# A change to a kernel

A Trainium2 kernel in Tile. Each change is traced through the code before it is run; then its result is given, and at the end why.

## The inputs

From the reference program:

~~~python
kernel_name = 'mk_seq_preln_d1_jaxref_r4_48d2ce'
~~~

The reference program's inputs, by name, type and shape:

~~~text
L0_attn_x: float32 [4, 2048, 256]
L0_attn_ln_w: float32 [256]
L0_attn_ln_b: float32 [256]
L0_attn_W_in: float32 [256, 1024]
L0_attn_conv_w: float32 [512, 1, 4]
L0_attn_conv_b: float32 [512]
L0_attn_W_xproj: float32 [512, 144]
L0_attn_W_dt: float32 [16, 512]
L0_attn_b_dt: float32 [512]
L0_attn_A_log: float32 [512, 64]
L0_attn_D: float32 [512]
L0_attn_W_out: float32 [512, 256]
L0_ffn_w_gate: int32 [768, 256]
L0_ffn_w_up: int32 [768, 256]
L0_ffn_w_down: int32 [256, 768]
~~~

## The kernel

This version passes the check below. Parts that the changes do not touch are left out, as marked.

~~~python
import numpy as np
from collections import deque
from contextlib import ExitStack
import concourse.bass as bass
import concourse.tile as tile
import concourse.bacc as _bacc
from concourse import mybir
from concourse.bass_utils import run_bass_kernel_spmd
from concourse.masks import make_identity
from concourse._compat import with_exitstack
F32 = mybir.dt.float32
BF16 = mybir.dt.bfloat16
I32 = mybir.dt.int32
AF = mybir.ActivationFunctionType
ALU = mybir.AluOpType
PSUM = bass.MemoryType.PSUM
DRAM = bass.MemoryType.DRAM
P = 128
T = 512
DM = 256
DI = 512
NS = 64
HID = 768
EPS = 1e-5
NRING = 3
NA = 4
NPS = 4
EXP_LN = "natural_log_exp_and_others"
LAT = {"PE": 195, "ACT": 137, "DVE": 150, "POOL": 150, "SP": 0, ("ACT", "PE"): 190, ("DVE", "DVE"): 130}
SLOPE = 15.0
LEAD = 200.0
LAG = -300.0
C_PACE = 1.3
CIN = 4
AHEAD = 2000.0
TICK = 10240 / 3
WARM = 3060
KEEP = 4000
D_SPAN = (8, 244)
MUL_MARGIN = 0
MUL_LEAD = 600.0
W_STEP = 10
E_SPAN = (140, 200)
SPARE = {}
WINDOW = 0
def lag(src, dst):
    return LAT.get((src, dst), 0.0 if src == dst else LAT[src])
class Buf:
    __slots__ = ("tag", "left", "t", "slot", "turn", "view")
    def __init__(self, tag, turn, view):
        self.tag, self.turn, self.view = tag, turn, view
        self.left, self.t, self.slot = 0, None, None
class Part(tuple):
    def __new__(cls, b, i, view):
        p = super().__new__(cls, (b, i))
        p.view = view
        return p
    @property
    def t(self):
        return self.view(self[0].t.rearrange("p a t -> p (a t)"))
class Op:
    __slots__ = ("eng", "cost", "fn", "step", "bufs", "wait", "succ", "est", "end", "idx", "kind", "key", "then", "cols")
class Planner:
    def __init__(self, phys, ordered, alias):
        self.phys, self.alias = phys, alias
        self.free = {k: [(0.0, None, i) for i in range(len(v))] for k, v in phys.items()}
        self.turns, self.next, self.taken = {}, {}, set()
        self.ordered = ordered
        self.writer, self.readers = {}, {}
        self.ops = []
        self.kind = "S"
    def buf(self, tag):
        tag, view = self.alias.get(tag, (tag, None))
        t = tag if tag in self.ordered else tag + self.kind
        b = Buf(tag, self.turns.get(t, 0), view)
        self.turns[t] = b.turn + 1
        return b
    def op(self, eng, cost, fn, r=(), w=(), alloc=(), step=0.0, after=(), cols=0):
        o = Op()
        o.cols = cols
        o.eng, o.cost, o.fn, o.step, o.kind = eng, cost, fn, step, self.kind
        o.succ, o.est, o.end, o.idx, o.key = [], 0.0, None, len(self.ops), None
        deps = set()
        bufs = []
        for k in tuple(r) + tuple(w) + tuple(alloc):
            b = k
            while isinstance(b, tuple):
                b = b[0]
            if isinstance(b, Buf) and b not in bufs:
                bufs.append(b)
                b.left += 1
        o.bufs = bufs
        for k in r:
            if k in self.writer:
                deps.add(self.writer[k])
        for k in w:
            if k in self.writer:
                deps.add(self.writer[k])
            deps.update(self.readers.get(k, ()))
        for k in r:
            self.readers.setdefault(k, []).append(o)
        for k in w:
            self.writer[k] = o
            self.readers[k] = []
        deps.discard(o)
        o.then = []
        o.wait = len(deps) + len(after)
        for d in after:
            d.then.append(o)
        for d in deps:
            d.succ.append(o)
        self.ops.append(o)
        return o
    def allocatable(self, o, kind_limit):
# ... lines 115 to 130 left out
    def commit(self, o, start, end):
        for b in o.bufs:
            if b.t is None:
                f = self.free[b.tag]
                f.sort(key=lambda x: x[0])
                b.slot = f.pop(0)[2]
                b.t = self.phys[b.tag][b.slot]
                if b.view:
                    b.t = b.view(b.t)
                if b.tag in self.ordered or o.kind == "D":
                    self.taken.add((b.tag, b.turn))
                    n = self.next.get(b.tag, 0)
                    while (b.tag, n) in self.taken:
                        n += 1
                    self.next[b.tag] = n
        o.end = end
        for b in o.bufs:
            b.left -= 1
            if not b.left:
                self.free[b.tag].append((end, o.eng, b.slot))
        for s in o.succ:
            s.est = max(s.est, end + lag(o.eng, s.eng))
            s.wait -= 1
            if not s.wait:
                self.ready[s.eng].append(s)
        for s in o.then:
            s.est = max(s.est, start)
            s.wait -= 1
            if not s.wait:
                self.ready[s.eng].append(s)
    def run(self, mul):
        clock = {e: 0.0 for e in ("PE", "ACT", "DVE", "POOL", "SP")}
        busy = dict(clock)
        wire = 0.0
        cols, recent = {}, deque()
        cur = 0
        self.ready = {e: [] for e in list(clock) + ["MUL"]}
        for o in self.ops:
            if not o.wait:
                self.ready[o.eng].append(o)
        left = len(self.ops)
        def bias(o):
            if o.kind == "S":
                return 0.0
            return max(LAG, min(LEAD, SLOPE * (o.step - cur)))
        while left:
            best = None
            for e, now in clock.items():
                pick = None
                for o in self.ready[e]:
# ... lines 181 to 184 left out
                    if e == "SP" and o.kind == "S":
                        t = max(t, wire - AHEAD)
                    sc = (t + bias(o), o.idx)
                    if pick is None or sc < pick[0]:
                        pick = (sc, t, [o])
                if e in ("POOL", "DVE") and self.ready["MUL"]:
                    m = min(self.ready["MUL"], key=lambda o: o.idx)
                    if e == "POOL":
                        ms = sorted(
                            (o for o in self.ready["MUL"] if o.key[0] == m.key[0]), key=lambda o: o.idx
                        )
                        sc = 0.0
                    else:
                        ms = [m]
                        sc = max(LAG, min(MUL_LEAD, SLOPE * (m.step - MUL_MARGIN - cur)))
                    t = max(now, max(o.est for o in ms))
                    sc = (t + sc, m.idx)
                    if pick is None or sc < pick[0]:
                        pick = (sc, t, ms)
# ... lines 204 to 208 left out
                cost = 147 + 1077 * len(os) if e == "POOL" else 602
                mul(e, os)
                clock[e] = end = t + cost
                busy[e] += cost
                for o in os:
                    self.ready["MUL"].remove(o)
                    o.eng = e
                    self.commit(o, t, end)
                left -= len(os)
                continue
            o = os[0]
            self.ready[e].remove(o)
            cost, times = o.cost, 1
            if e == "PE":
                i = int(t / TICK)
                if cols.get(i - 1, 0) < WARM:
                    cost *= 2
                n = o.cols or o.cost * 2.4
                while recent and recent[0][0] < t - TICK:
                    recent.popleft()
                if o.key == "decay" and sum(c for _, c in recent) < KEEP:
                    times = 2
                    cost *= 2
                    n *= 2
                recent.append((t + cost, n))
                i = int((t + cost) / TICK)
                cols[i] = cols.get(i, 0) + n
            if e == "SP":
                clock[e] = t + 625
                wire = max(wire, t + 1275) + o.cost
                end = wire + 985
                busy[e] += o.cost
            else:
                clock[e] = end = t + cost
                busy[e] += cost
            if o.key == "scan":
                cur += 1
            self.commit(o, t, end)
            for _ in range(times):
                o.fn()
            left -= 1
        return clock, busy
def layout_constants():
    sel = np.zeros((128, 16, 128), np.float32)
    for s in range(3):
        for d in range(2):
            for p in range(16):
                sel[s * 32 + d * 16 + p, p, d * 64 : (d + 1) * 64] = 1.0
    ext = np.zeros((128, 4, 3, 16), np.float32)
    perm = np.zeros((128, 128), np.float32)
    for cg in range(4):
        for i in range(2):
            for t in range(8):
                for d in range(2):
                    c = d * 8 + cg * 2 + i
                    ext[cg * 32 + i * 16 + 2 * t + d, t // 2, 2 * (t % 2), c] = 1.0
                    perm[(t // 2) * 32 + (t % 2) * 16 + c, d * 64 + (cg * 2 + i) * 8 + t] = 1.0
    return sel, ext, perm
@with_exitstack
def mamba_ffn_kernel(
    ctx: ExitStack,
    tc: tile.TileContext,
    x, ln_w, ln_b, W_in, conv_w, conv_b, W_xproj, W_dt, b_dt, A_log, Dp, W_out,
    w_gate, w_up, w_down, sel, ext, perm, out,
):
    nc = tc.nc
    B, L, _ = x.shape
    NQ = L // T
    ctx.enter_context(tc.manual_schedule())
    cp = ctx.enter_context(tc.tile_pool(name="cp", bufs=1))
    pp = ctx.enter_context(tc.tile_pool(name="pp", bufs=1, space=PSUM))
    dr = ctx.enter_context(tc.tile_pool(name="dr", bufs=1, space=DRAM))
    def tiles(tag, n, shape, dt=F32, pool=cp):
        return [pool.tile(shape, dt, tag="%s%d" % (tag, i), name="%s%d" % (tag, i)) for i in range(n)]
    phys = {
        "ring": tiles("ring", NRING, [P, 16, T]),
        "stk": tiles("stk", 2, [P, T], BF16),
        "w8": tiles("w8", 1, [P, 4, T]),
        "w4": tiles("w4", 4, [P, 2, T]),
        "w2": tiles("w2", 3, [P, T]),
        "pk": tiles("pk", 1, [P, 2, T], BF16),
        "xi": tiles("xi", 2, [P, T + 3]),
        "b2": tiles("b2", 2, [P, T]),
        "yl": tiles("yl", 2, [P, T]),
        "mm": tiles("mm", 1, [P, 8, 16, 8]),
        "yt": tiles("yt", 3, [P, 8, P]),
        "s4": tiles("s4", 8, [P, 4]),
        "mv": tiles("mv", 2, [P, 4, 2]),
        "bst": tiles("bst", 4, [P, 6]),
        "a": tiles("a", NA, [P, T], F32, pp),
        "ps": tiles("ps", NPS, [P, T], F32, pp),
    }
    pl = Planner(phys, set(phys) - {"ps"}, {})
    op, buf = pl.op, pl.buf
    nc.scalar.preload_act_table_set(EXP_LN)
    def const(tag, shape, dt=F32):
        return cp.tile(shape, dt, tag=tag, name=tag)
    ident = const("ident", [P, P])
    make_identity(nc, ident)
    win = const("win", [P, 2, 2 * DI])
    wxp = const("wxp", [P, 2, 3, 16])
    wbc = const("wbc", [P, 4, 128])
    wdt = const("wdt", [P, DI])
    wout = const("wout", [P, 4, DM])
    cw = const("cw", [P, 4, 4])
    cb = const("cb", [P, 4])
    bdt = const("bdt", [P, 4])
    dd = const("dd", [P, 4])
    lnw = const("lnw", [P, 2])
    lnb = const("lnb", [P, 2])
    selb = const("selb", [P, 16, P], BF16)
    exs = const("exs", [P, 4, 3, 16])
    prm = const("prm", [P, P])
    a2 = const("a2", [P, 2, P])
    a2f = a2.rearrange("p j n -> p (j n)")
    wgu = const("wgu", [P, 2, 2 * HID])
    wd = const("wd", [P, 6, DM])
    cz = const("cz", [P, 32, 3, 16])
    carry = const("carry", [P, 256])
    ctail = const("ctail", [P, 4, 3])
    nc.gpsimd.memset(wxp.rearrange("p a b c -> p (a b c)"), 0.0)
    nc.gpsimd.memset(wdt, 0.0)
    for t in phys["stk"]:
        nc.gpsimd.memset(t, 0.0)
    nc.gpsimd.memset(cz.rearrange("p a b c -> p (a b c)"), 0.0)
    def dve(n=T, ptr=False, fast=False):
        return 69 + n * (0.52 if fast else 1.0417) + (61 if ptr else 0)
    def act(n=T, psum=False, ptr=0):
        return n * 0.834 + (51 if psum else 93) + 93 * ptr
    def load(dst, src, nbytes, r=(), w=(), **k):
        return op("SP", nbytes / 360.0, lambda: nc.sync.dma_start(dst(), src), r, w, **k)
    def store(dst, src, nbytes, r=(), w=(), **k):
        return op("SP", nbytes / 360.0, lambda: nc.sync.dma_start(dst, src()), r, w, **k)
    def tok(t):
        return t.t.rearrange("p a t -> p (a t)").rearrange("p (s c) -> p s c", s=4)
    def halves(t):
        return [(t, 0), (t, 1)]
    def job(pieces, reads, ev, alloc=()):
        ps = buf("ps")
        for i, (cost, f) in enumerate(pieces):
            op("PE", cost, lambda f=f: f(ps.t), reads, [ps], alloc=alloc if i == 0 else ())
        ev(ps)
    def tiny(out, a, x, b, op0, op1, sl=slice(0, 4)):
        def f():
            nc.vector.scalar_tensor_tensor(
                out.t[:, sl], a.t[:, sl], x, b.t[:, sl, 1] if b.tag == "mv" else b.t[:, sl], op0, op1
            )
        op("DVE", 77, f, [a, b], [out])
    def inverse_root(ve, rs, t, sl=slice(0, 4)):
        op("ACT", 100, lambda: nc.scalar.activation(rs.t[:, sl], ve.t[:, sl], AF.Ln), [ve], [rs])
        op("ACT", 100, lambda: nc.scalar.activation(rs.t[:, sl], rs.t[:, sl], AF.Exp, scale=-0.5), [rs], [rs])
        tiny(t, rs, 1.0, rs, ALU.mult, ALU.mult, sl)
        tiny(t, t, -0.5, ve, ALU.mult, ALU.mult, sl)
        tiny(rs, t, 1.5, rs, ALU.add, ALU.mult, sl)
    def layer_norm_twice(src):
        rs, nm, mv, ve, t = layer_norm(src)
        r2 = buf("s4")
        tiny(t, rs, 1.0, rs, ALU.mult, ALU.mult)
        tiny(ve, t, 1.0, mv, ALU.mult, ALU.mult)
        op("DVE", 77, lambda: nc.vector.tensor_scalar(ve.t, ve.t, EPS, None, ALU.add), [ve], [ve])
        inverse_root(ve, r2, t)
        tiny(t, nm, 1.0, r2, ALU.mult, ALU.mult)
        tiny(r2, r2, 1.0, rs, ALU.mult, ALU.mult)
        op("DVE", 77, lambda: nc.vector.tensor_scalar(rs.t, rs.t, 1.0, None, ALU.add), [rs], [rs])
        return (rs, nm), (r2, t)
    def framed(t, b):
        return t[:, b // 2, b % 2 : b % 2 + 2, :].rearrange("p a c -> p (a c)")
    def layer_norm(src, blocks=range(4)):
        sl = slice(blocks[0], blocks[-1] + 1)
        mv, ve, rs, t, nm = buf("mv"), buf("s4"), buf("s4"), buf("s4"), buf("s4")
        def stats(s):
            st = buf("bst")
            op("DVE", 335, lambda: nc.vector.bn_stats(st.t, tok(src)[:, s, :]), [(src, s // 2)], [st])
            op("DVE", 77, lambda: nc.vector.bn_aggr(mv.t[:, s, :], st.t), [st], [mv])
        for s in blocks:
            stats(s)
        op("DVE", 77, lambda: nc.vector.tensor_scalar(ve.t[:, sl], mv.t[:, sl, 1], EPS, None, ALU.add), [mv], [ve])
        inverse_root(ve, rs, t, sl)
        op(
            "DVE", 77,
            lambda: nc.vector.scalar_tensor_tensor(nm.t[:, sl], mv.t[:, sl, 0], -1.0, rs.t[:, sl], ALU.mult, ALU.mult),
            [mv, rs], [nm],
        )
        return rs, nm, mv, ve, t
    def normalise(dst, src, sc, blocks=range(4)):
        rs, nm = sc[0:2]
        def one(s):
            op(
                "ACT", act(DM, ptr=2),
                lambda: nc.scalar.activation(
                    tok(dst)[:, s, :], tok(src)[:, s, :], AF.Identity,
                    bias=nm.t[:, s : s + 1], scale=rs.t[:, s : s + 1],
                ),
                [(src, s // 2), rs, nm], [(dst, s // 2)],
            )
        for s in blocks:
            one(s)
    def transposes(src, c, ev, blocks=range(4)):
        def one(s):
            return (
                110,
                lambda ps: nc.tensor.transpose(
                    ps[:, (s - blocks[0]) * P : (s - blocks[0] + 1) * P], tok(src)[:, s, c * P : (c + 1) * P], ident
                ),
            )
        job([one(s) for s in blocks], [(src, h) for h in sorted({s // 2 for s in blocks})], ev)
    def project(w, o, xT, ev, wk_=()):
        def one(c):
            return (
                860,
                lambda ps: nc.tensor.matmul(
                    ps, w[:, c, o : o + P], xT.t[:, c, :], start=(c == 0), stop=(c == 1)
                ),
            )
        job([one(c) for c in range(2)], [(xT, 0), (xT, 1)] + list(wk_), ev)
    R = 3
    rsum = [dr.tile([P, 4, DM], F32, tag="rsum%d" % i, name="rsum%d" % i) for i in range(R)]
    szd = [dr.tile([P, 4, T], F32, tag="szd%d" % i, name="szd%d" % i) for i in range(R)]
    qd = [dr.tile([P, 4, T], F32, tag="qd%d" % i, name="qd%d" % i) for i in range(R)]
    csc = [dr.tile([64, T], F32, tag="csc%d" % i, name="csc%d" % i) for i in range(R)]
    d0s = [dr.tile([2, 256], F32, tag="d0s%d" % i, name="d0s%d" % i) for i in range(R)]
    dusc = [
        [dr.tile([2, P, T], F32, tag="dusc%d_%d" % (i, h), name="dusc%d_%d" % (i, h)) for h in range(2)]
        for i in range(R)
    ]
    dsc = [
        [dr.tile([3, 2, P, T], BF16, tag="dsc%d_%d" % (i, h), name="dsc%d_%d" % (i, h)) for h in range(2)]
        for i in range(R)
    ]
    def part(b, i, n):
        return Part(b, i, lambda f: f[:, i * DM : i * DM + n])
# ... lines 440 to 468 left out
    def sel_cast(h, st):
        op(
            "DVE", dve(fast=True),
            lambda: nc.vector.tensor_copy(selb.rearrange("k p m -> k (p m)")[:, h * T : (h + 1) * T], st.t),
            [st], [("selb", h)],
        )
    def decay_rates(al):
# ... lines 476 to 483 left out
        )
        def one(j):
            return (
                110,
                lambda ps: nc.tensor.transpose(ps[:, j * P : (j + 1) * P], al2.t[:, j * P : (j + 1) * P], ident),
            )
        def ev(ps):
            op("ACT", act(256, True), lambda: nc.scalar.activation(a2f, ps.t[:, 0:256], AF.Exp), [ps], ["a2"])
        job([one(j) for j in range(2)], [al2], ev)
        op("DVE", dve(256, fast=True), lambda: nc.vector.tensor_scalar(a2f, a2f, -1.0, None, ALU.mult), ["a2"], ["a2"])
    def ffn_weights():
        raw = [part(stage, i, DM) for i in range(18)]
        def fetch(m, h):
            i = m * 6 + h * 3
            if m < 2:
                src = (w_gate, w_up)[m][h * 3 * P : (h + 1) * 3 * P, :].rearrange("(k p) n -> p k n", p=P)
            else:
                src = w_down[h * P : (h + 1) * P, :].rearrange("p (k n) -> p k n", k=3)
            dst = part(stage, i, 3 * DM)
            load(
                lambda: dst.t.bitcast(I32).rearrange("p (k n) -> p k n", k=3), src, 393216, w=raw[i : i + 3]
            )
        def one(i):
            m, k = i // 6, i % 6
            if m < 2:
                dst = wgu[:, :, m * HID + k * P : m * HID + (k + 1) * P]
            else:
                dst = wd[:, (k % 3) * 2 : (k % 3) * 2 + 2, (k // 3) * P : (k // 3 + 1) * P]
            key = raw[i]
            op(
                "DVE", dve(DM, fast=True),
                lambda: nc.vector.tensor_scalar(key.t, key.t.bitcast(I32), 1.0 / 127.0, None, ALU.mult),
                [key], [key],
            )
            def tr(c):
                return (
                    110,
                    lambda ps: nc.tensor.transpose(
                        ps[:, c * P : (c + 1) * P], key.t[:, c * P : (c + 1) * P], ident
                    ),
                )
            def ev(ps):
                op(
                    "ACT", act(DM, True),
                    lambda: nc.scalar.copy(dst, ps.t[:, 0:256].rearrange("p (c m) -> p c m", c=2)),
                    [ps], [("wgu", m, k) if m < 2 else ("wd", k // 3, k % 3)],
                )
            job([tr(0), tr(1)], [key], ev)
# ... lines 532 to 538 left out
    def load_x(n):
        b, q = n // NQ, n % NQ
        xt = buf("w4")
        xv = x[b, q * T : (q + 1) * T, :].rearrange("(s p) c -> p s c", p=P)
        if n == 0:
            for h in range(2):
                load(lambda h=h: tok(xt)[:, 2 * h : 2 * h + 2, :], xv[:, 2 * h : 2 * h + 2, :], 262144, w=[(xt, h)])
        else:
            load(lambda: tok(xt), xv, 524288, w=halves(xt))
        return xt
# ... lines 549 to 557 left out
        def ev_t(c):
            def ev(ps):
                op(
                    "ACT", act(T, True, 2),
                    lambda: nc.scalar.activation(
                        xnT.t[:, c, :], ps.t, AF.Identity, bias=lnb[:, c : c + 1], scale=lnw[:, c : c + 1]
                    ),
                    [ps, "lnw", "lnb"], [(xnT, c)],
                )
            return ev
# ... lines 568 to 581 left out
                        "DVE", 77, lambda: nc.vector.tensor_copy(xi.t[:, 0:3], ctail[:, k, :]),
# ... lines 583 to 593 left out
                    "DVE", 77, lambda: nc.vector.tensor_copy(ctail[:, k, :], xi.t[:, T : T + 3]),
                    [(xi, 1)], [("ctail", k)],
                )
                def tap(j):
                    op(
                        "DVE", dve(T, True),
                        lambda: nc.vector.scalar_tensor_tensor(
                            u.t[:, k, :], xi.t[:, j : j + T], cw[:, k, j : j + 1], u.t[:, k, :],
                            ALU.mult, ALU.add,
                        ),
                        [(xi, 0), (xi, 1), (u, k)], [(u, k)],
                    )
# ... lines 606 to 612 left out
    def project_z(n):
        xnT = rest[n][0]
        szs = gates[n] = [buf("w4"), buf("w4")]
        def ev_z(k):
            def ev(ps):
                op(
                    "ACT", act(T, True), lambda: nc.scalar.copy(szs[k // 2].t[:, k % 2, :], ps.t),
                    [ps], [(szs[k // 2], k % 2)],
                )
            return ev
        for k in range(4):
            project(win, DI + k * P, xnT, ev_z(k), ["win"])
    def mix(n):
# ... lines 626 to 629 left out
        def mm_bc(k):
            return (
                860,
                lambda ps: nc.tensor.matmul(ps, wbc[:, k, :], u.t[:, k, :], start=(k == 0), stop=(k == 3)),
            )
        def ev_bc(ps):
            ct = buf("w2") if n else part(stage, 18, T)
            op("ACT", act(T, True), lambda: nc.scalar.copy(b2.t[0:64, :], ps.t[0:64, :]), [ps], [(b2, 0)])
            op("ACT", act(T, True), lambda: nc.scalar.copy(ct.t[64:128, :], ps.t[64:128, :]), [ps], [ct])
            op("SP", 364, lambda: nc.sync.dma_start(b2.t[64:128, :], b2.t[0:64, :]), [(b2, 0)], [(b2, 1)])
            store(csc[r], lambda: ct.t[64:128, :], 131072, [ct], [("csc", r)])
        job([mm_bc(k) for k in range(4)], uk + ["wbc"], ev_bc)
    def softplus(n, m):
# ... lines 643 to 648 left out
        else:
            e, rl, w, pk = buf("w2"), buf("w2"), buf("w2"), buf("pk")
        def lo():
            return rl.t.bitcast(BF16)[:, 0:T]
        def ev(ps):
            bb = bdt[:, k : k + 1]
            op("ACT", act(T, True, 1), lambda: nc.scalar.activation(e.t, ps.t, AF.Abs, bias=bb), [ps, "bdt"], [e])
            op("ACT", act(T, True, 1), lambda: nc.scalar.activation(rl.t, ps.t, AF.Relu, bias=bb), [ps, "bdt"], [rl])
        job(
            [(860, lambda ps: nc.tensor.matmul(ps, wdt[:, k * P : (k + 1) * P], dtr.t[:, 0:T], start=True, stop=True))],
            [dtr, "wdt"], ev,
        )
        op("ACT", act(), lambda: nc.scalar.activation(e.t, e.t, AF.Exp, scale=-1.0), [e], [e])
        op("ACT", act(), lambda: nc.scalar.activation(w.t, e.t, AF.Copy, bias=1.0), [e], [w])
        op(
            "DVE", dve(),
            lambda: nc.vector.scalar_tensor_tensor(e.t, w.t, -1.0, e.t, ALU.add, ALU.subtract),
            [w, e], [e],
        )
        op("ACT", act(), lambda: nc.scalar.activation(w.t, w.t, AF.Ln), [w], [w])
        op("DVE", dve(), lambda: nc.vector.tensor_tensor(w.t, w.t, e.t, ALU.subtract), [w, e], [w])
        op("DVE", dve(), lambda: nc.vector.tensor_tensor(rl.t, rl.t, w.t, ALU.add), [rl, w], [rl])
        if q:
            store(
                d0s[r][k // 2, (k % 2) * P : (k % 2 + 1) * P], lambda: rl.t[:, 0:1], 36000, [rl], [("d0", r, k)]
            )
        op("ACT", act(), lambda: nc.scalar.copy(pk.t[:, 0, :], rl.t), [rl], [(pk, 0)])
        op("DVE", dve(), lambda: nc.vector.tensor_tensor(w.t, rl.t, u.t[:, k, :], ALU.mult), [rl, (u, k)], [w])
        store(dusc[r][h][i], lambda: w.t, 262144, [w], [("dusc", r, h, i)])
        op("DVE", dve(), lambda: nc.vector.tensor_tensor(e.t, rl.t, pk.t[:, 0, :], ALU.subtract), [rl, (pk, 0)], [e])
        op("ACT", act(), lambda: nc.scalar.copy(pk.t[:, 1, :], e.t), [e], [(pk, 1)])
        op(
            "DVE", dve(), lambda: nc.vector.tensor_tensor(lo(), e.t, pk.t[:, 1, :], ALU.subtract),
            [e, (pk, 1)], [rl],
        )
        store(
            dsc[r][h][0:2, i].rearrange("j p t -> p j t"), lambda: pk.t, 262144, [(pk, 0), (pk, 1)],
            [("dsc", r, h, i)],
        )
        store(dsc[r][h][2, i], lo, 131072, [rl], [("dsl", r, h, i)])
    def front_b(n):
        b, q, r = n // NQ, n % NQ, n % R
        xnT, u = rest[n]
        uk = [(u, k) for k in range(4)]
        if n:
            project_z(n)
            szs = gates[n]
            zk = [(z, k) for z in szs for k in range(2)]
            def silu():
                nc.scalar.activation(u.t, u.t, AF.Silu)
                for h in range(2):
                    nc.scalar.activation(szs[h].t, szs[h].t, AF.Silu)
                nc.scalar.preload_act_table_set(EXP_LN)
            op("ACT", 6240, silu, uk + zk, uk + zk)
        else:
            def silu_a():
                nc.scalar.activation(u.t[:, 0:3, :], u.t[:, 0:3, :], AF.Silu)
            def silu_b():
                nc.scalar.activation(u.t[:, 3, :], u.t[:, 3, :], AF.Silu)
                nc.scalar.preload_act_table_set(EXP_LN)
            op("ACT", 2660, silu_a, uk[0:3], uk[0:3])
            op("ACT", 1800, silu_b, uk[3:4], uk[3:4])
        dtr = buf("xi")
        def mm_dt(k):
            return (
                240,
                lambda ps: nc.tensor.matmul(
                    ps[32 * k : 32 * k + 32, :], framed(wxp, k), u.t[:, k, :], start=True, stop=True
                ),
            )
        def ev_dt(ps):
            op("ACT", act(T, True), lambda: nc.scalar.copy(dtr.t[:, 0:T], ps.t), [ps], [dtr])
        job([mm_dt(k) for k in range(4)], uk + ["wxp"], ev_dt)
        rest[n] = (xnT, u, dtr)
        for m in range(2 if n == 0 else 0):
            softplus(n, m)
        mix(n)
        for m in range(4 if n else 0):
            softplus(n, m)
        if n:
            gate(n)
    def gate(n):
        r = n % R
        u = rest[n][1]
        if n == 0:
            for m in (2, 3):
                softplus(0, m)
            project_z(0)
        szs = gates[n]
        if n == 0:
            zk = [(z, k) for z in szs for k in range(2)]
            def silu():
                for h in range(2):
                    nc.scalar.activation(szs[h].t, szs[h].t, AF.Silu)
                nc.scalar.preload_act_table_set(EXP_LN)
            op("ACT", 4500, silu, zk, zk)
        def one(k):
            z = szs[k // 2]
            if k % 2 == 1:
                store(
                    qd[r][:, k - 1 : k + 1, :], lambda: u.t[:, k - 1 : k + 1, :], 524288, [(u, k - 1), (u, k)],
                    [("qd", r, k - 1), ("qd", r, k)],
                )
                store(
                    szd[r][:, k - 1 : k + 1, :], lambda: z.t, 524288, [(z, 0), (z, 1)],
                    [("szd", r, k - 1), ("szd", r, k)],
                )
        for k in range(4):
            one(k)
    def gate_y(n, y2, hf, rh, ld):
        r = n % R
        def fetch(w):
            src = (szd, qd)[w][r]
            load(
                lambda: ld[w].t.rearrange("p (d t) -> p d t", d=2),
                src.rearrange("p (d h) t -> p d h t", d=2)[:, :, hf, rh * 256 : (rh + 1) * 256],
                262144, r=[(("szd", "qd")[w], r, hf), (("szd", "qd")[w], r, hf + 2)], w=[ld[w]] if w == 0 else [(ld[1], 0), (ld[1], 1)],
            )
        for w in range(2):
            fetch(w)
        yield
        yt = yts[n, hf]
        ps = buf("ps")
        def mm(j):
            op(
                "PE", 220,
                lambda: nc.tensor.matmul(
                    ps.t[:, j * P : (j + 1) * P], yt.t[:, rh * 4 + j, :], prm, start=(j == 0), stop=(j == 3)
                ),
                [(yt, k) for k in range(8)] + ["prm"], [ps],
            )
        def skip(d):
            v = lambda: ld[1].t[:, d * 256 : (d + 1) * 256].rearrange("p (r t) -> p r t", r=4)
            k = d * 2 + hf
            op(
                "DVE", dve(256, True),
                lambda: nc.vector.scalar_tensor_tensor(
                    v(), v(), dd[:, k : k + 1], ps.t.rearrange("p (r d t) -> p d r t", r=4, d=2)[:, d], ALU.mult, ALU.add
                ),
                [ps, (ld[1], d), "dd"], [(ld[1], d)],
            )
        for j in range(4):
            mm(j)
        for d in range(2):
            skip(d)
        op(
            "DVE", dve(),
            lambda: nc.vector.tensor_tensor(
                y2.t.rearrange("p (d h) (x r t) -> p d h x r t", d=2, x=2, r=4)[:, :, hf, rh],
                ld[1].t.rearrange("p (d r t) -> p d r t", d=2, r=4),
                ld[0].t.rearrange("p (d r t) -> p d r t", d=2, r=4),
                ALU.mult,
            ),
            [(ld[1], 0), (ld[1], 1), ld[0]], [(y2, hf, rh)],
        )
    def mm_tok(w, src, s, k, ks):
        return (
            430,
            lambda ps: nc.tensor.matmul(
                ps[:, (s % 2) * DM : (s % 2 + 1) * DM],
                src(k)[:, s * P : (s + 1) * P],
                w[:, k, :],
                start=(k == ks[0]),
                stop=(k == ks[-1]),
            ),
        )
    def ev_add(x1, h):
        def ev(ps):
            op(
                "DVE", dve(),
                lambda: nc.vector.tensor_tensor(
                    tok(x1)[:, h * 2 : h * 2 + 2, :],
                    tok(x1)[:, h * 2 : h * 2 + 2, :],
                    ps.t.rearrange("p (s c) -> p s c", s=2),
                    ALU.add,
                ),
                [ps, (x1, h)], [(x1, h)],
            )
        return ev
    def back(n):
        r = n % R
        b, q = n // NQ, n % NQ
        y2 = buf("w8")
        for hf in range(2):
            for rh in range(2):
                ld = [buf(("yl", "w2")[rh]) for _ in range(2)]
                for _ in gate_y(n, y2, hf, rh, ld):
                    pass
        x1 = buf("w4")
        load(lambda: tok(x1), rsum[r], 524288, r=[("rsum", r)], w=[(x1, 0), (x1, 1)])
        for h in range(2):
            yk = [(y2, hf, h) for hf in range(2)]
            job(
                [mm_tok(wout, lambda k: y2.t[:, k, :], s, k, range(4)) for s in (2 * h, 2 * h + 1) for k in range(4)],
                yk + ["wout"], ev_add(x1, h),
            )
        store(rsum[r], lambda: tok(x1), 524288, halves(x1), [("rsum", r)])
    def back_b(n):
        r = n % R
        b, q = n // NQ, n % NQ
        x1 = buf("w4")
        load(lambda: tok(x1), rsum[r], 524288, r=[("rsum", r)], w=halves(x1))
        sc = layer_norm(x1)
        xn = buf("w4")
        normalise(xn, x1, sc)
        xT = buf("w4")
        def ev_t(c):
            def ev(ps):
                op("ACT", act(T, True), lambda: nc.scalar.copy(xT.t[:, c, :], ps.t), [ps], [(xT, c)])
            return ev
        for c in range(2):
            transposes(xn, c, ev_t(c))
        hma, hmb = buf("w8"), buf("w4")
        def hm(k):
            return hma.t[:, k, :] if k < 4 else hmb.t[:, k - 4, :]
        hk = [(hma, k) for k in range(4)] + [(hmb, k) for k in range(2)]
        def ev_g(k):
            def ev(ps):
                op("ACT", act(T, True), lambda: nc.scalar.copy(hm(k), ps.t), [ps], [hk[k]])
            return ev
        def ev_u(k):
            def ev(ps):
                op(
                    "DVE", dve(), lambda: nc.vector.tensor_tensor(hm(k), hm(k), ps.t, ALU.mult),
                    [ps, hk[k]], [hk[k]],
                )
            return ev
        for k in range(6):
            project(wgu, k * P, xT, ev_g(k), [("wgu", 0, k)])
        def silu():
            nc.scalar.activation(hma.t, hma.t, AF.Silu)
            nc.scalar.activation(hmb.t, hmb.t, AF.Silu)
            nc.scalar.preload_act_table_set(EXP_LN)
# ... lines 882 to 885 left out
        for h in range(2):
# ... lines 887 to 889 left out
            )
        store(
            out[b, q * T : (q + 1) * T, :].rearrange("(s p) c -> p s c", p=P), lambda: tok(x1), 524288,
            [(x1, 0), (x1, 1)], [],
        )
    def project_out(y2, x1, h, hf):
        ks = (hf, hf + 2)
        job(
            [mm_tok(wout, lambda k: y2.t[:, k, :], s, k, ks) for s in (2 * h, 2 * h + 1) for k in ks],
            [(y2, hf, h), "wout"], ev_add(x1, h),
        )
    last = {}
    def back_early(n):
        y2, x1 = buf("w8"), buf("w4")
        load(lambda: tok(x1), rsum[n % R], 524288, r=[("rsum", n % R)], w=halves(x1))
        gs = [
            gate_y(n, y2, hf, rh, [buf(t), buf(t)])
            for hf in range(2)
            for rh, t in enumerate(("yl", "w2"))
        ]
        for rh in range(2):
            next(gs[rh])
        for rh in range(2):
# ... lines 913 to 916 left out
        for rh in range(2):
            next(gs[2 + rh])
        last["back"] = y2, x1, gs[2:]
    def back_last(n):
        b, q = n // NQ, n % NQ
        y2, x1, gs = last["back"]
# ... lines 923 to 930 left out
        def norm(h):
            normalise(xn, x1, layer_norm(x1, bl[h]), bl[h])
        def ev_t(c, h):
            def ev(ps):
                op(
                    "ACT", act(256, True), lambda: nc.scalar.copy(xT.t[:, c, half[h]], ps.t[:, 0:256]),
                    [ps], [(xT, c, h)],
                )
            return ev
        def hm(k):
            return hma.t[:, k, :] if k < 4 else hmb.t[:, k - 4, :]
        def hk(k, h):
            return (hma if k < 4 else hmb, k, h)
        def ev_g(k, h):
            def ev(ps):
                op(
                    "ACT", act(256, True), lambda: nc.scalar.copy(hm(k)[:, half[h]], ps.t[:, 0:256]),
                    [ps], [hk(k, h)],
                )
            return ev
        def ev_u(k, h):
            def ev(ps):
                v = hm(k)[:, half[h]]
                nc.vector.tensor_tensor(v, v, ps.t[:, 0:256], ALU.mult)
            return lambda ps: op("DVE", dve(256), lambda: ev(ps), [ps, hk(k, h)], [hk(k, h)])
        def project_half(o, h, ev, wk_):
            def one(c):
                return (
                    430,
                    lambda ps: nc.tensor.matmul(
                        ps[:, 0:256], wgu[:, c, o : o + P], xT.t[:, c, half[h]], start=(c == 0), stop=(c == 1)
                    ),
                )
            job([one(c) for c in range(2)], [(xT, 0, h), (xT, 1, h), wk_], ev)
        def silu(h):
            ks = [hk(k, h) for k in range(6)]
            def f():
                for t in (hma, hmb):
                    nc.scalar.activation(t.t[:, :, half[h]], t.t[:, :, half[h]], AF.Silu)
            op("ACT", 1550 + 1283 * (h == 0), f, ks, ks)
        norm(0)
        norm(1)
        def turn(h):
            for c in range(2):
                transposes(xn, c, ev_t(c, h), bl[h])
# ... lines 976 to 990 left out
        for h in range(2):
# ... lines 992 to 995 left out
            ov = out[b, q * T : (q + 1) * T, :].rearrange("(s p) c -> p s c", p=P)[:, 2 * h : 2 * h + 2, :]
            store(ov, lambda h=h: tok(x1)[:, 2 * h : 2 * h + 2, :], 262144, [(x1, h)], [])
    C2 = {}
    def fill_c(n):
        c2 = buf("yl")
        at = n * 256 + 12
        load(lambda: c2.t, csc[n % R][None].to_broadcast([2, 64, T]), 262144, r=[("csc", n % R)], w=[c2], step=at)
        def one(d, i):
            h = slice(d * 64, (d + 1) * 64)
            op(
                "DVE", dve(256, fast=True) + 60,
                lambda: nc.vector.tensor_copy(
                    cz.rearrange("p k j (t d) -> p k j t d", d=2)[h, :, 2 * i, :, d],
                    c2.t.rearrange("p (k i t) -> p k i t", i=2, t=8)[h, :, i, :],
                ),
                [c2], [("cz", d, i)], step=at,
            )
        for d in range(2):
            for i in range(2):
                one(d, i)
    def carry_over(n, h):
        r, a0 = n % R, buf("w2")
        sl = slice(h * P, (h + 1) * P)
        at = n * 256 - 60 * (1 - h)
        ck = [("carry", h * 8 + i) for i in range(8)]
        load(
            lambda: a0.t[:, 0:P], d0s[r][:, None, sl].to_broadcast([2, 64, P]), 65536,
            r=[("d0", r, k) for k in range(4)], w=[a0], step=at,
        )
        op(
            "DVE", dve(P), lambda: nc.vector.tensor_tensor(a0.t[:, 0:P], a0.t[:, 0:P], a2f[:, sl], ALU.mult),
            [a0, "a2"], [a0], step=at,
        )
        op("ACT", act(P), lambda: nc.scalar.activation(a0.t[:, 0:P], a0.t[:, 0:P], AF.Exp), [a0], [a0], step=at)
        op(
            "DVE", dve(P), lambda: nc.vector.tensor_tensor(carry[:, sl], carry[:, sl], a0.t[:, 0:P], ALU.mult),
            [a0] + ck, ck, step=at,
        )
    def group(G):
# ... lines 1035 to 1038 left out
        pl.kind = "S"
        stk = buf("stk")
        stl = load(
            lambda: stk.t[0:96, :], dsc[r][h][:, :, row : row + 16, :], 98304,
            r=[(d, r, h, i) for d in ("dsc", "dsl") for i in range(2)], w=[stk],
        )
        ring = buf("ring")
        keys = [(ring, k) for k in range(16)]
        heads = [(ring, k, 0) for k in range(16)]
        def load_du(a, m):
            src = dusc[r][h][:, row + a : row + a + m, :].rearrange("d p t -> d (p t)")
            o = load(
                lambda: ring.t[:, a : a + m, :].rearrange("p a t -> p (a t)"),
                src[:, None, :].to_broadcast([2, 64, m * T]),
                m * 262144,
                r=[("dusc", r, h, 0), ("dusc", r, h, 1)],
                w=keys[a : a + m] + heads[a : a + m],
                after=[stl] if G == 0 and a == 4 else [last["du"]] if "du" in last else [],
            )
            last["du"] = o
        def mul(p):
            o = op("MUL", 0, None, [(b2, 0), (b2, 1), keys[p]], [keys[p]], step=G * 16 + p)
            o.key = (G * 4 + p // 4, ring, p, b2, 0 if first else 1)
        for c in range(4):
            for a, m in ((0, 1), (1, 1), (2, 2)) if G == 0 and c == 0 else ((4 * c, 4),):
                load_du(a, m)
            for p in range(4):
                mul(c * 4 + p)
        if not first:
            op(
                "DVE", 69 + 17 + 61,
                lambda: nc.vector.scalar_tensor_tensor(
                    ring.t[:, :, 0], ring.t[:, :, 0], b2.t[:, 0:1], carry[:, g * 16 : g * 16 + 16], ALU.mult, ALU.add
                ),
                [("carry", g), (b2, 0), (b2, 1)] + heads, heads,
            )
        def pair(p):
            idx = g * 16 + p
            a = buf("a")
            o = op(
                "PE", 216, lambda: nc.tensor.matmul(a.t, selb[:, p, :], stk.t, start=True, stop=True),
                [stk, ("selb", p // 4)], [a], cols=512,
            )
            o.key = "decay"
            op(
                "ACT", 571,
                lambda: nc.scalar.activation(a.t, a.t, AF.Exp, scale=a2f[:, idx : idx + 1]), [a, "a2"], [a],
            )
            def scan():
                v = ring.t[:, p, :]
                nc.vector.tensor_tensor_scan(v, a.t, v, 0.0, ALU.mult, ALU.add)
            o = op("DVE", 602, scan, [a, keys[p], heads[p]], [keys[p]])
            o.key = "scan"
        for p in range(16):
            pair(p)
        if (n + 1) % NQ:
            op(
                "DVE", 77,
                lambda: nc.vector.tensor_copy(carry[:, g * 16 : g * 16 + 16], ring.t[:, :, T - 1]),
                keys, [("carry", g)],
            )
        pl.kind = "C"
        s0 = (G + 1) * 16
        mm = buf("mm")
        czk = [("cz", d, i) for d in range(2) for i in range(2)]
        def unit(pm, r8):
            def f():
                for k in range(8):
                    cg, i = k % 4, k // 4
                    blk = r8 * 8 + cg * 2 + i
                    nc.tensor.matmul(
                        pm.t[cg * 32 : cg * 32 + 32, (r8 % 4) * P : (r8 % 4 + 1) * P],
                        framed(cz, blk),
                        ring.t[:, :, blk * 8 : blk * 8 + 8],
                        start=(i == 0),
                        stop=(i == 1),
                    )
            return f
        for hb in range(2):
            pm = buf("ps")
            for j in range(4):
                r8 = hb * 4 + j
                op(
                    "PE", 592, unit(pm, r8), keys + czk, [pm], step=s0 + 1 + C_PACE * r8,
                    after=[last["ext"]] if "ext" in last else [], cols=1024,
                )
            def evac(hb=hb, pm=pm):
                nc.scalar.copy(
                    mm.t[:, hb * 4 : hb * 4 + 4].rearrange("p r a t -> p (r a t)"), pm.t
                )
            op("ACT", act(T, True), evac, [pm], [(mm, hb)], step=s0 + 5 * C_PACE * (1 + hb))
        if g % 8 == 0:
            yts[n, h] = buf("yt")
        yt = yts[n, h]
        ex = buf("ps")
        def ext():
            for jl in range(2):
                for jh in range(4):
                    nc.tensor.matmul(
                        ex.t[jh * 32 : jh * 32 + 32, 0:P],
                        framed(exs, jh * 2 + jl),
                        mm.t[:, :, :, jh * 2 + jl],
                        start=(jl == 0),
                        stop=(jl == 1),
                    )
        last["ext"] = op("PE", 592, ext, [(mm, 0), (mm, 1), "exs"], [ex], alloc=[yt], step=s0 + 18, cols=1024)
        def put():
            nc.scalar.copy(
                yt.t[:, :, (g % 8) * 16 : (g % 8) * 16 + 16],
                ex.t[:, 0:P].rearrange("p (r a) -> p r a", r=8),
            )
        op("ACT", 160, put, [ex], [(yt, g % 8)], step=s0 + 20)
        if g == 15 and n + 1 < NT:
            fill_c(n + 1)
    def dense(parts, n, span=D_SPAN):
        pl.kind = "D"
        a = len(pl.ops)
        for f, arg in parts:
            f(*arg)
        os = pl.ops[a:]
        tot = sum(o.cost for o in os)
        t, lo, hi = 0.0, n * 256 + span[0], n * 256 + span[1]
        for o in os:
            o.step = lo + (hi - lo) * t / tot if n >= 0 else -1000
            t += o.cost
    def mul(eng, os):
        _, ring, p, b2, a = os[0].key
        m = len(os)
        v = ring.t[:, p : p + m, a:T]
        e = nc.gpsimd if eng == "POOL" else nc.vector
        if m > 1:
            e.tensor_tensor(v, v, b2.t[:, None, a:T].to_broadcast([P, m, T - a]), ALU.mult)
        else:
            v = ring.t[:, p, a:T]
            e.tensor_tensor(v, v, b2.t[:, a:T], ALU.mult)
    NT = B * NQ
    stage = buf("ring")
    pl.kind = "D"
    x0 = load_x(0)
# ... lines 1178 to 1188 left out
    for n in range(NT):
        parts = []
        if n == 0:
            parts.append((gate, (0,)))
        if n + 1 < NT:
            parts.append((front, (n + 1,)))
        if n > 0:
            parts.append((back, (n - 1,)))
        if n + 1 < NT:
            parts.append((front_a, (n + 1,)))
# ... lines 1199 to 1218 left out
):
# ... lines 1220 to 1227 left out
    ins = {}
    for i, a in enumerate(arrays):
        name = "in%d" % i
        aps.append(
            nc.dram_tensor(name, a.shape, mybir.dt.from_np(a.dtype), kind="ExternalInput").ap()
        )
        ins[name] = a
    o = nc.dram_tensor("out", L0_attn_x.shape, F32, kind="ExternalOutput").ap()
# ... lines 1236 to 1240 left out
~~~

## The check

Each version is built for the chip and then run in the instruction-level simulator with its race detector on. The run must end, and the outputs must be finite and agree with the reference within bounds. A version can fail by a data race, a semaphore race, a deadlock, NaN or inf, wrong values, a read of memory that it has not written, or a refusal by the build. The simulator fills memory that was never written with NaN and refuses most reads of bytes that still belong to an earlier tile. Tile gives a tile its slot at its first write; tiles of one tag take their slots in the order in which the code first writes them, while other ready work may be reordered; a deadlock over slots is found when the kernel is built.

## Change 1, to the kernel above

~~~diff
--- before.py
+++ after.py
@@ -24,6 +24,7 @@
 EPS = 1e-5
 NRING = 3
 NA = 4
+SCAN = 2
 NPS = 4
 EXP_LN = "natural_log_exp_and_others"
 LAT = {"PE": 195, "ACT": 137, "DVE": 150, "POOL": 150, "SP": 0, ("ACT", "PE"): 190, ("DVE", "DVE"): 130}
@@ -242,7 +243,7 @@
                 clock[e] = end = t + cost
                 busy[e] += cost
             if o.key == "scan":
-                cur += 1
+                cur += SCAN
             self.commit(o, t, end)
             for _ in range(times):
                 o.fn()
@@ -295,7 +296,7 @@
         "s4": tiles("s4", 8, [P, 4]),
         "mv": tiles("mv", 2, [P, 4, 2]),
         "bst": tiles("bst", 4, [P, 6]),
-        "a": tiles("a", NA, [P, T], F32, pp),
+        "a": tiles("a", NA // SCAN, [P, SCAN, T], F32, pp),
         "ps": tiles("ps", NPS, [P, T], F32, pp),
     }
     pl = Planner(phys, set(phys) - {"ps"}, {})
@@ -331,6 +332,8 @@
     for t in phys["stk"]:
         nc.gpsimd.memset(t, 0.0)
     nc.gpsimd.memset(cz.rearrange("p a b c -> p (a b c)"), 0.0)
+    for t in phys["a"]:
+        nc.vector.memset(t[:, :, 0], 0.0)
     def dve(n=T, ptr=False, fast=False):
         return 69 + n * (0.52 if fast else 1.0417) + (61 if ptr else 0)
     def act(n=T, psum=False, ptr=0):
@@ -742,19 +745,11 @@
                     nc.scalar.activation(szs[h].t, szs[h].t, AF.Silu)
                 nc.scalar.preload_act_table_set(EXP_LN)
             op("ACT", 4500, silu, zk, zk)
-        def one(k):
-            z = szs[k // 2]
-            if k % 2 == 1:
-                store(
-                    qd[r][:, k - 1 : k + 1, :], lambda: u.t[:, k - 1 : k + 1, :], 524288, [(u, k - 1), (u, k)],
-                    [("qd", r, k - 1), ("qd", r, k)],
-                )
-                store(
-                    szd[r][:, k - 1 : k + 1, :], lambda: z.t, 524288, [(z, 0), (z, 1)],
-                    [("szd", r, k - 1), ("szd", r, k)],
-                )
-        for k in range(4):
-            one(k)
+        for h in range(2):
+            us, zs = [(u, 2 * h), (u, 2 * h + 1)], halves(szs[h])
+            sl = slice(2 * h, 2 * h + 2)
+            store(qd[r][:, sl, :], lambda sl=sl: u.t[:, sl, :], 524288, us, [("qd", r, k) for k in (2 * h, 2 * h + 1)])
+            store(szd[r][:, sl, :], lambda z=szs[h]: z.t, 524288, zs, [("szd", r, k) for k in (2 * h, 2 * h + 1)])
     def gate_y(n, y2, hf, rh, ld):
         r = n % R
         def fetch(w):
@@ -762,7 +757,8 @@
             load(
                 lambda: ld[w].t.rearrange("p (d t) -> p d t", d=2),
                 src.rearrange("p (d h) t -> p d h t", d=2)[:, :, hf, rh * 256 : (rh + 1) * 256],
-                262144, r=[(("szd", "qd")[w], r, hf), (("szd", "qd")[w], r, hf + 2)], w=[ld[w]] if w == 0 else [(ld[1], 0), (ld[1], 1)],
+                262144, r=[(("szd", "qd")[w], r, hf), (("szd", "qd")[w], r, hf + 2)],
+                w=halves(ld[w]) if w else [ld[w]],
             )
         for w in range(2):
             fetch(w)
@@ -778,15 +774,13 @@
                 [(yt, k) for k in range(8)] + ["prm"], [ps],
             )
         def skip(d):
-            v = lambda: ld[1].t[:, d * 256 : (d + 1) * 256].rearrange("p (r t) -> p r t", r=4)
             k = d * 2 + hf
-            op(
-                "DVE", dve(256, True),
-                lambda: nc.vector.scalar_tensor_tensor(
-                    v(), v(), dd[:, k : k + 1], ps.t.rearrange("p (r d t) -> p d r t", r=4, d=2)[:, d], ALU.mult, ALU.add
-                ),
-                [ps, (ld[1], d), "dd"], [(ld[1], d)],
-            )
+            def f():
+                v = ld[1].t[:, d * 256 : (d + 1) * 256].rearrange("p (r t) -> p r t", r=4)
+                nc.vector.scalar_tensor_tensor(
+                    v, v, dd[:, k : k + 1], ps.t.rearrange("p (r d t) -> p d r t", r=4, d=2)[:, d], ALU.mult, ALU.add
+                )
+            op("DVE", dve(256, True), f, [ps, (ld[1], d), "dd"], [(ld[1], d)])
         for j in range(4):
             mm(j)
         for d in range(2):
@@ -799,7 +793,7 @@
                 ld[0].t.rearrange("p (d r t) -> p d r t", d=2, r=4),
                 ALU.mult,
             ),
-            [(ld[1], 0), (ld[1], 1), ld[0]], [(y2, hf, rh)],
+            halves(ld[1]) + [ld[0]], [(y2, hf, rh)],
         )
     def mm_tok(w, src, s, k, ks):
         return (
@@ -1072,25 +1066,44 @@
                 ),
                 [("carry", g), (b2, 0), (b2, 1)] + heads, heads,
             )
-        def pair(p):
-            idx = g * 16 + p
+        def pairs(p):
             a = buf("a")
-            o = op(
-                "PE", 216, lambda: nc.tensor.matmul(a.t, selb[:, p, :], stk.t, start=True, stop=True),
-                [stk, ("selb", p // 4)], [a], cols=512,
-            )
-            o.key = "decay"
-            op(
-                "ACT", 571,
-                lambda: nc.scalar.activation(a.t, a.t, AF.Exp, scale=a2f[:, idx : idx + 1]), [a, "a2"], [a],
-            )
+            done = [[] for _ in range(SCAN)]
+            def apart(i, inst):
+                for k in range(SCAN):
+                    for other in done[k] if k != i else ():
+                        tc.declare_no_dep(inst.ins, other.ins, reason="another bank")
+                done[i].append(inst)
+            def decay(i):
+                o = op(
+                    "PE", 216,
+                    lambda: apart(
+                        i, nc.tensor.matmul(a.t[:, i, 1:T], selb[:, p + i, :], stk.t[:, 1:T], start=True, stop=True)
+                    ),
+                    [stk, ("selb", p // 4)], [(a, i)], cols=512,
+                )
+                o.key = "decay"
+                idx = g * 16 + p + i
+                op(
+                    "ACT", 571,
+                    lambda: apart(
+                        i,
+                        nc.scalar.activation(
+                            a.t[:, i, 1:T], a.t[:, i, 1:T], AF.Exp, scale=a2f[:, idx : idx + 1]
+                        ),
+                    ),
+                    [(a, i), "a2"], [(a, i)],
+                )
+            for i in range(SCAN):
+                decay(i)
             def scan():
-                v = ring.t[:, p, :]
-                nc.vector.tensor_tensor_scan(v, a.t, v, 0.0, ALU.mult, ALU.add)
-            o = op("DVE", 602, scan, [a, keys[p], heads[p]], [keys[p]])
+                v = ring.t[:, p : p + SCAN, :].rearrange("p a t -> p (a t)")
+                nc.vector.tensor_tensor_scan(v, a.t.rearrange("p a t -> p (a t)"), v, 0.0, ALU.mult, ALU.add)
+            ks = keys[p : p + SCAN]
+            o = op("DVE", 69 + SCAN * 533, scan, [(a, i) for i in range(SCAN)] + ks + heads[p : p + SCAN], ks)
             o.key = "scan"
-        for p in range(16):
-            pair(p)
+        for p in range(0, 16, SCAN):
+            pairs(p)
         if (n + 1) % NQ:
             op(
                 "DVE", 77,
~~~

### Trace

1. Hunks in the diff's order.
- `SCAN = 2` is added beside `NA = 4`.
- `cur += SCAN` runs per op whose key is "scan".
- `phys["a"]` becomes `tiles("a", NA // SCAN, [P, SCAN, T], F32, pp)`: two PSUM tiles of [128, 2, 512] fp32.
- A setup `nc.vector.memset(t[:, :, 0], 0.0)` runs on both.
- `gate` folds `one(k)` into a loop over `h`.
- `gate_y` rewrites its `w=` list with `halves`, `skip` gets an inner `f`, and the final multiply's read list uses `halves`.
- `pair(p)` becomes `pairs(p)`: two decay matmuls and two Exps over columns 1:T, `tc.declare_no_dep` calls between halves, one scan of 1024 elements, and `range(0, 16, SCAN)`.

2. PSUM space. One "a" tile is 2*512*4 = 4096 bytes per partition, exactly two banks. Two tiles take four banks, and "ps" takes `NPS` = 4 tiles of 2 KiB. The total is eight of eight, as the old four plus four was. Tile pads PSUM to a bank, so `a.t[:, 0, :]` is one bank and `a.t[:, 1, :]` the next.

3. Operands of the matmul. The output `a.t[:, i, 1:T]` is 511 fp32 columns from byte 4 of its bank to byte 2047, so it stays in one bank. `stk.t[:, 1:T]` is bf16 from byte 2, a multiple of its element size, and has 511 columns to match. `selb[:, p + i, :]` is [128, 128]. The Exp reads and writes the same 511 fp32 columns with scale `a2f[:, idx : idx + 1]`. All are aligned; the memset is a 4-byte write by the vector engine, which may write PSUM.

4. Who writes column 0 of each half before the scan reads it? The scan reads `a.t.rearrange("p a t -> p (a t)")`, elements 0..1023. Elements 0 and 512 are written only by the setup memset over both tiles and both halves; 1..511 and 513..1023 come from matmul and Exp. The tiles are made once with `bufs=1` and distinct tags, and the Planner only hands out the same objects again, so no new tile claims the bytes. Does `start=True` wipe column 0? The Trainium skill's PSUM page says that such a matmul clears written bits over the bank, while bytes it does not write keep their data and stay readable by VectorE. The zeros last for every later turn.

5. Does the joined scan give the old values? Old: state = a[0]*0.0 + v[0] = v[0], then a[t]*state + v[t]. New first half: 0*0.0 + v[0] = v[0]. At element 512: 0*state + v[p+1][0] = v[p+1][0], with a finite state. So the old initial value of zero is reproduced at both starts. For non-first blocks the head op already put b2*du + carry in column 0 of all sixteen rows; neither the head value nor its use changes.

6. Loop by hand. p = 0: `idx` = g*16 and g*16+1, ring rows 0:2, keys 0 and 1, heads 0 and 1, selb key 0. p = 6: rows 6:8, both selb rows in block `p // 4` = 1. p = 14: rows 14:16, selb rows 14 and 15 in block 3. With even p, p+1 never crosses a multiple of four, so the single `("selb", p // 4)` read covers both. `ring.t[:, p : p + SCAN, :]` is 1024 contiguous floats, so the flattening is legal, and the scan writes its own input element by element as before.

7. Planner bookkeeping. Each `buf("a")` is counted by five ops: two PE, two ACT, one DVE; `(a, i)` unwraps to `a`. The first committed decay sets `b.t`; the second finds it set. The scan's commit takes `left` to zero and frees the slot. Could two slots block? Decay 0 and 1 share one slot, so no half-filled tile waits for another. The scan then needs only keys and heads, which depend on loads, muls and the head op, none of which takes an "a" slot. `allocatable` is partly left out; the tag stays in `ordered`, and turns still run 0, 1, 2. No cycle appears in the printed lines.

8. `cur`. Formerly 16 scans per group raised it by 16; now 8 scans raise it by 2 each. Steps such as `G * 16 + p` keep their scale. Only planning is affected.

9. Late binding. `decay(i)` is a function, so `i` and `idx` are fixed per call; `p`, `a` and `done` belong to one `pairs` call. In `gate` the lambdas bind `sl=sl` and `z=szs[h]`. In `skip`, `d` and `k` belong to the call. Rows and keys in `gate` match the old k = 1 and k = 3 trips: slices 0:2 and 2:4. `halves(ld[w]) if w else [ld[w]]` equals the old list, as does `halves(ld[1]) + [ld[0]]`.

10. Does `declare_no_dep` drop a needed wait? `apart` pairs an instruction only with entries of `done[k]`, k != i, inside the same tile turn. The pairs are matmul/Exp of half 0 against matmul/Exp of half 1, with disjoint bytes in different banks, so neither a byte race nor a bank conflict follows. A doubled decay (`times = 2`) appends to its own list only. matmul i to Exp i remains, as does Exp i to scan, because the scan is never passed to `apart`.

11. Could an edge that the removed one implied be lost? The next turn's matmul 0 must wait for the previous scan of that slot; that pair is untouched. Matmul 1 overlaps the same scan's second bank and has its own edge. It also stands behind matmul 0 on TensorE, where the Trainium skill's TensorE page says matmuls start and complete in program order. For Exp 0, when matmul 1 was issued between, the edge to matmul 0 must survive; the overlap is kept at bank level, and matmul 1 is not in bank 0, so it does not displace matmul 0 there. How the call acts inside the builder is not stated.

12. Neighbours in PSUM. The scan reads two banks of one tile while PE and ACT work on the other tile's two banks. The advanced-details page of the Trainium skill states that one instruction may read several PSUM banks. The memset and the first matmul share a bank on different engines; nothing is declared for that pair, so their ordering stays automatic. The scan's read of the zeros lies behind matmul and Exp in the same bank, hence behind the memset.

13. Weighing. Some `group` and `kernel` lines are left out and are not guessed at. The riskiest new access is the scan's read of elements 0 and 512, closed by the `memset` together with the `1:T` slices. Second is the dropped edge set, closed by `if k != i` and the bank-sized halves. No printed line leads to a failure, so the forecast is a pass, with residual doubt about the builder's handling of the declared non-dependencies.

Verdict before the run: it passes the check (chance of passing: 83 in 100).

### Result

The version was refused by the build.

~~~text
ValueError: declare_no_dep: I-447 -> I-446 (reason: another bank) is not allowed: it is a manual_schedule() region's issue order on PE
  line 1249, in kernel: with tile.TileContext(nc) as tc:
~~~

## Trying a fix

The message names a declaration from I-447 to I-446 and refuses it because that pair is the manual schedule's issue order on PE. The only PE instructions that reach `apart` are decay matmuls. When the matmul of half 1 is issued, `for other in done[k] if k != i else ()` finds the matmul of half 0 in `done[0]` and declares the two independent. `nc = tc.nc` is followed by `tc.manual_schedule()`, so one engine's order is part of the schedule. The change's test compares halves only, never engines. The two Exps make the same slip on ACT. The repair here keeps declarations for the pairs on different engines, a matmul against the other half's Exp, and makes none within PE or ACT. Filtering in `apart` covers both engines at once.

~~~diff
--- before.py
+++ after.py
@@ -1069,15 +1069,16 @@
         def pairs(p):
             a = buf("a")
-            done = [[] for _ in range(SCAN)]
-            def apart(i, inst):
-                for k in range(SCAN):
-                    for other in done[k] if k != i else ():
+            done = []
+            def apart(i, eng, inst):
+                for k, e, other in done:
+                    if k != i and e != eng:
                         tc.declare_no_dep(inst.ins, other.ins, reason="another bank")
-                done[i].append(inst)
+                done.append((i, eng, inst))
             def decay(i):
                 o = op(
                     "PE", 216,
                     lambda: apart(
-                        i, nc.tensor.matmul(a.t[:, i, 1:T], selb[:, p + i, :], stk.t[:, 1:T], start=True, stop=True)
+                        i, "PE",
+                        nc.tensor.matmul(a.t[:, i, 1:T], selb[:, p + i, :], stk.t[:, 1:T], start=True, stop=True),
                     ),
                     [stk, ("selb", p // 4)], [(a, i)], cols=512,
@@ -1088,5 +1089,5 @@
                     "ACT", 571,
                     lambda: apart(
-                        i,
+                        i, "ACT",
                         nc.scalar.activation(
                             a.t[:, i, 1:T], a.t[:, i, 1:T], AF.Exp, scale=a2f[:, idx : idx + 1]
~~~

No declaration now joins two PE or two ACT instructions, so the refused kind of pair is gone. The remaining pairs, a matmul and the other half's Exp, touch disjoint bytes in different banks, and each Exp keeps its edge to its own matmul. No tile, slot or space total changes. The remaining risk is a rule of the builder about cross-engine declarations, or a fault in the scan or the column-0 zeros that the refusal hid. A pass is likely. Chance of passing: 85 in 100.

The patched version passed the check.

The run confirms that the build accepts the declarations left between PE and ACT, and that scan, zeros and outputs pass the check; the patched version was not run on a chip. The patch cures the fault. It gives up only the same-engine declarations, whose order the region fixes anyway, and keeps the joined scan and the cross-engine freedom. No run tests the Exp pairs alone, so that ACT pairs are refused too is read from the wording of the message, which names only a PE pair. Nor does a run test a version without any declaration: the ones between PE and ACT are kept because the change wants them, not because the check was shown to need them.

## Why change 1 failed

The deciding rule comes from the message: a `declare_no_dep` on a pair that is a `manual_schedule()` region's issue order on an engine is not allowed. Disjoint bytes and separate banks do not lift it. Before the change, `pair(p)` wrote one single-bank tile per turn with one matmul (issued twice when `times = 2`) and one Exp, and made no such declaration, so these lines could not meet the rule.

The trace in hindsight. Step 10 fell short: what it says of bytes and banks holds, but it asked only whether `declare_no_dep` would drop a needed wait, and closed on "disjoint bytes in different banks". Its list, "matmul/Exp of half 0 against matmul/Exp of half 1", includes matmul against matmul on PE, but it never asked whether such a pair may be declared at all. The printed code shows `tc.manual_schedule()` and an `apart` with no engine test, so same-engine pairs arise on every schedule.

Step 11 relied on TensorE's program order for its own argument, the very order that the call tried to disclaim, and left "How the call acts inside the builder is not stated" open. Step 13 carried that only as residual doubt, and its "No printed line leads to a failure" was false. It took `if k != i` as closing the risk of the declarations, although that test separates halves and not engines.

The counts in steps 2, 3 and 7 recount correctly. The patched version keeps the two-bank tiles, the column-0 zeros and the joined scan, and its pass agrees with what steps 4 and 5 say of them.

To carry over. When a change adds `declare_no_dep` inside a `manual_schedule()` region, list the engine of both instructions in every pair that the loop produces; here a pair on one engine was refused because its order is the region's issue order.
